# A change to a kernel

A Trainium2 kernel in raw Bass. Each change is traced through the code before it is run; then its result is given, and at the end why.

## The inputs

From the reference program:

~~~python
kernel_name = 'mk_decoder_postln_d1_seqx_r8_c9b5de'
~~~

The reference program's inputs, by name, type and shape:

~~~text
x: float32 [2, 512, 128]
ctx_1024: float32 [2, 32, 128]
L0_attn_Wq: float32 [128, 128]
L0_attn_bq: float32 [128]
L0_attn_Wk: float32 [128, 128]
L0_attn_bk: float32 [128]
L0_attn_Wv: float32 [128, 128]
L0_attn_bv: float32 [128]
L0_attn_Wo: float32 [128, 128]
L0_attn_bo: float32 [128]
L0_attn_rel_key: float32 [256, 8]
L0_xattn_ln_g: float32 [128]
L0_xattn_ln_b: float32 [128]
L0_xattn_Wq: float32 [128, 1024]
L0_xattn_Wkv: float32 [128, 2048]
L0_xattn_Wm: float32 [128, 1024]
L0_xattn_Wo: float32 [1024, 128]
L0_xattn_bo: float32 [128]
L0_ffn_wg: float32 [128, 8]
L0_ffn_W: float32 [8, 128, 128]
L0_ffn_b: float32 [8, 128]
~~~

## The kernel

This version passes the check below. Parts that the changes do not touch are left out, as marked.

~~~python
from contextlib import ExitStack
import concourse.bass as bass
from concourse import mybir
from concourse.alu_op_type import AluOpType as ALU
F32 = mybir.dt.float32
BF16 = mybir.dt.bfloat16
ACT = mybir.ActivationFunctionType
AX = mybir.AxisListType
P = 128
NB, S, E = 2, 512, 128
T = S // P
EPS = 1e-5
NEG = -1e30
H, HD, REL = 16, 8, 256
QI = P // H
GI = 32
GT = GI // QI
G = S // GI
WIN = S - QI
TW = WIN + GI
SCALE_A = HD ** -0.5
def chunks(g):
    return -(-GI * (g + 1) // P)
TR0 = [sum(chunks(k) for k in range(g)) for g in range(G + 1)]
NTR = TR0[G]
assert NTR % 4 == 0
XD, M = 64, 32
NP = 8
KEYS = S + M
KH = KEYS // 2
NU = NP * T
SCALE_B = XD ** -0.5
NE, CAP = 8, NB * S // 8
EXPERT_BANKS = (0, 2, 6)
TT = NB * T
PREP_1 = (1, 3, 5, 7)
WO_0, LN_0, APPLY_0, LN_1, APPLY_1, XN_0 = 17, 18, 20, 21, 23, 24
PIECES_0 = (25, 26, 27, 28)
LNS = ((0, "attention"), (0, "inner"), (1, "attention"), (1, "inner"), (0, "memories"), (1, "memories"))
LN_BEGIN, LN = 2 * T + 1, 3 * T + 1
N_LOADS_A, N_LOADS_B = 8, 9
def decoder_layer(nc, x, ctx, wq, bq, wk, bk, wv, bv, wo, bo, rel, ln_g, ln_b, xwq, xwkv, xwm, xwo, xbo,
                  wg, we, be, out):
    with ExitStack() as stack:
        def sb(name, shape, dt=F32):
            return stack.enter_context(nc.sbuf_tensor(name, shape, dt))
        def sem(name):
            return stack.enter_context(nc.semaphore(name))
# ... lines 49 to 51 left out
        before = sb("before", [P, P], BF16)
# ... lines 53 to 90 left out
        x2 = sb("x2", [P, TT, E])
        w_pair = [sb(f"w_pair{k}", [P, 4, P]) for k in range(2)]
        xnT = [sb(f"xnT{b}", [P, S]) for b in range(NB)]
        q_pair = [sb(f"q_pair{k}", [P, S]) for k in range(2)]
        k_head = [[sb(f"k_head{k}{h}", [P, KEYS]) for h in range(2)] for k in range(2)]
        v_pair = [sb(f"v_pair{k}", [P, T, P]) for k in range(2)]
        vm_pair = [sb(f"vm_pair{k}", [M, P]) for k in range(2)]
        prob_b = [sb(f"prob_b{h}", [P, KEYS]) for h in range(2)]
        stat_b = sb("stat_b", [P, 3, 2])
        probT_b = [sb(f"probT_b{h}", [P, T, P]) for h in range(2)]
        probTm = sb("probTm", [M, 2, P])
        outT_b = sb("outT_b", [P, NP, S])
        x2T = sb("x2T", [P, TT * P])
        lg = sb("lg", [P, TT, NE])
# ... lines 105 to 112 left out
        q_scratch = nc.dram_tensor("q_scratch", (NB, P, S), F32, kind="Internal").ap()
        bank = stack.enter_context(nc.psum_tensor("bank", [P, 8, 512], F32))
# ... lines 115 to 117 left out
        g_const, v_set, pe_set, a_set = sem("g_const"), sem("v_set"), sem("pe_set"), sem("a_set")
# ... lines 119 to 125 left out
        pe_pj, a_pj, v_pj = sem("pe_proj"), sem("a_proj"), sem("v_proj")
        pe_sb, v_maxb, a_expb, v_rcb, v_nb, g_nb = sem("pe_scores_b"), sem("v_max_b"), sem("a_exp_b"), sem("v_recip_b"), sem("v_norm_b"), sem("g_norm_b")
        pe_trb, v_evb, v_evm, a_evb, pe_pvb, a_ob = sem("pe_transposed_b"), sem("v_evac_b"), sem("v_evac_mem"), sem("a_evac_b"), sem("pe_pv_b"), sem("a_out_b")
# ... lines 129 to 135 left out
        def stand_alone(eng, name):
            eng.sem_inc(passed[name])
        block = stack.enter_context(nc.Block())
        @block.sync
        def _(sp):
# ... lines 141 to 156 left out
            def load_pair(p, k):
                for j, src in enumerate((xwq[:, bass.ds(p * P, P)], xwkv[:, bass.ds(p * P, P)],
                                         xwkv[:, bass.ds(p * P + NP * P, P)], xwm[:, bass.ds(p * P, P)])):
                    sp.dma_start(w_pair[k][:, j, :], src).then_inc(ld_pair[k], 16)
            load_pair(0, 0)
            load_pair(1, 1)
            for b in range(NB):
                with sp.Fori(1 - b, NP // 2) as r:
                    for k in range(2):
                        sp.wait_ge(pe_pj, r * 8 + (b * 4 * NP + 4 * (k - 1)))
                        load_pair(r * 2 + k, k)
            for n in range(TT // 4):
# ... lines 169 to 172 left out
        def _(pool):
            def masked(out, base, mult, pattern, op, fill, n):
                pool.wait_ge(g_const, n)
                pool.affine_select(out=out, in_=out, compare_op=op, fill=fill, base=base, pattern=pattern,
                                   channel_multiplier=mult).then_inc(g_const, 1)
            pool.memset(ident[:], 0.0).then_inc(g_const, 1)
            masked(ident[:], 0, 1, [[-1, P]], ALU.not_equal, 1.0, 1)
            pool.memset(head_mask[:], 1.0).then_inc(g_const, 1)
            masked(head_mask[:], 0, 1, [[-HD, H]], ALU.is_ge, 0.0, 3)
            masked(head_mask[:], HD - 1, -1, [[HD, H]], ALU.is_ge, 0.0, 4)
            pool.memset(toep[:], 0.0).then_inc(g_const, 1)
            masked(toep[:], WIN - QI * HD, 1, [[-1, TW]], ALU.is_ge, NEG, 6)
            for k in range(2):
                pool.memset(q_pos[k][:], 0.0).then_inc(g_const, 1)
            pool.memset(ones_row[:], 1.0).then_inc(g_const, 1)
            for k in range(2):
                masked(q_pos[k][:].rearrange("p (t i) h -> p t i h", i=QI), -QI * HD, 1,
                       [[0, GT], [-1, QI], [0, H]], ALU.not_equal, 1.0, 9)
            pool.memset(power[:], -0.5).then_inc(g_const, 1)
            pool.memset(ones_bf[:], 1.0).then_inc(g_const, 1)
            pool.memset(before[:], 1.0).then_inc(g_const, 1)
            masked(before[:], -1, -1, [[1, P]], ALU.is_ge, 0.0, 15)
            pool.iota(rank[:], [[-1, NE]], base=NE, channel_multiplier=0, allow_small_or_imprecise_dtypes=True).then_inc(g_const, 1)
            def build(gg):
                k, b, g = gg % 2, gg // G, gg % G
                if g == 0:
                    pool.wait_ge(a_prep, b + 1)
                if gg >= 2:
                    pool.wait_ge(pe_sa, GT * (gg - 1))
                cols = qT[b][:, GI * g:GI * (g + 1)].unsqueeze(2).broadcast_to([P, GI, H])
                pool.tensor_tensor(q_heads[k][:], cols, head_mask[:].unsqueeze(1).broadcast_to([P, GI, H]),
                                   ALU.mult).then_inc(g_build, 1)
                if g == 0:
                    pool.wait_ge(sc_r, 16 * QI * (b + 1))
                if b > 0:
                    pool.wait_ge(g_build, 2 * gg + 1)
                n = QI * HD
                part = slice(n * b, n * (b + 1))
                rep = q_rep[part, :, GI * g:GI * (g + 1)].rearrange("p h (t i) -> p t i h", i=QI)
                pick = head_mask[part, QI * b:QI * (b + 1)].unsqueeze(1).unsqueeze(3).broadcast_to([n, GT, QI, H])
                pool.tensor_tensor(q_pos[k][0:n].rearrange("p (t i) h -> p t i h", i=QI), rep, pick,
                                   ALU.mult).then_inc(g_build, 1)
                if b > 0:
                    pool.wait_ge(g_build, 2 * gg + 2)
            def rsqrt(n):
                pool.wait_ge(v_ln, LN * n + LN_BEGIN)
                pool.tensor_tensor(rstd[:, 0:T], var_eps[:, 0:T], power[:, 0:T], ALU.pow).then_inc(g_pow, 1)
            def normalise(u):
                pool.wait_ge(v_rcb, u * 2 + 2)
                stand_alone(pool, "pool")
                pool.tensor_scalar(prob_b[1][:], prob_b[1][:], stat_b[:, 2, 1:2], 1.0, ALU.mult,
                                   ALU.mult).then_inc(g_nb, 1)
            for gg in range(NB * G):
                if gg == LN_0 + 3:
                    rsqrt(0)
                if gg == LN_1 + 3:
                    rsqrt(1)
                build(gg)
            for u in range(3):
                normalise(u)
                if u:
                    rsqrt(u + 1)
            with pool.Fori(3, NU + 2) as u:
                normalise(u)
            rsqrt(4)
            with pool.Fori(NU + 2, NB * NU) as u:
                normalise(u)
            rsqrt(5)
            pool.wait_ge(v_lnf, 2 * TT + 1)
            pool.tensor_tensor(rstd[:], var_eps[:], power[:], ALU.pow).then_inc(g_powf, 1)
        @block.scalar
        def _(act):
            def copy(out, in_, done):
                act.activation(out, in_, ACT.Copy).then_inc(done, 1)
            act.dma_start(wo_sb[:], wo).then_inc(ld_b, 16)
            act.dma_start(xwo_sb[:], xwo.rearrange("(c p) n -> p c n", p=P)).then_inc(ld_b, 16)
# ... lines 249 to 257 left out
            copy(rel_ext[:, REL:2 * REL], r_cols, a_set)
            act.activation(rel_ext[:, 0:REL], r_cols[:, 0:1].broadcast_to([HD, REL]), ACT.Copy).then_inc(a_set, 1)
            rest = TW + QI - 2 * REL
            act.activation(rel_ext[:, 2 * REL:], r_cols[:, REL - 1:REL].broadcast_to([HD, rest]), ACT.Copy).then_inc(a_set, 1)
            act.wait_ge(a_set, 3)
            act.wait_ge(g_const, 10)
# ... lines 264 to 270 left out
            def prep_q(b, n):
                act.wait_ge(pe_prep, 4 * b + 2)
                act.activation(qT[b][:], bank[:, n, :], ACT.Identity, bias=bcols[:, 4:5],
                               scale=SCALE_A).then_inc(a_prep, 1)
            def xn_evac(b):
                act.wait_ge(pe_xn, b + 1)
                act.activation(xnT[b][:], bank[:, 7, :], ACT.Identity, bias=bcols[:, 3:4],
                               scale=bcols[:, 2:3]).then_inc(a_xn, 1)
            def exp_a(gg, t):
                act.wait_ge(v_maxa, GT * gg + t + 1)
                n = GI * (gg % G + 1)
                act.activation(prob_a[gg % 2][:, t, 0:n], bank[:, t, 0:n], ACT.Exp,
                               bias=stat_a[:, 0, gg % 2, t:t + 1], scale=1.0,
                               accum_out=stat_a[:, 1, gg % 2, t:t + 1]).then_inc(a_expa, 1)
            def piece(pg, k, j):
                if j == 3:
                    return
                act.wait_ge(pe_pj, pg * 4 + (j + 1))
                if j == 0:
                    act.activation(q_pair[k][:], bank[:, 7, :], ACT.Copy, scale=SCALE_B).then_inc(a_pj, 1)
                if j == 1:
                    copy(k_head[k][0][0:XD, 0:S], bank[0:XD, 7, :], a_pj)
                if j == 2:
                    for h in range(2):
                        part = slice(XD * h, XD * (h + 1))
                        copy(k_head[k][h][part, S:KEYS], bank[part, 7, 0:M], a_pj)
                    copy(vm_pair[k][:], bank[0:M, 7, P:2 * P], a_pj)
            def exp_b(u, h):
                act.wait_ge(v_maxb, u * 2 + (h + 1))
                act.activation(prob_b[h][:].rearrange("p (c n) -> p c n", c=2), bank[:, 2 * h:2 * h + 2, 0:KH],
                               ACT.Exp, bias=stat_b[:, 0, h:h + 1], scale=1.0,
                               accum_out=stat_b[:, 1, h:h + 1]).then_inc(a_expb, 1)
            act.wait_ge(v_set, 1)
            prep_q(0, 4)
            for t in range(GT):
                exp_a(0, t)
            for gg in range(NB * G):
# ... lines 308 to 312 left out
                if gg in PIECES_0:
                    piece(0, 0, PIECES_0.index(gg))
                if gg + 1 < NB * G:
                    exp_a(gg + 1, 0)
                for t in range(GT):
                    if gg + 1 < NB * G and t < GT - 1:
                        exp_a(gg + 1, t + 1)
                    if gg == NB * G - 1 and t < 2:
                        exp_b(0, t)
                    n = gg // G * NTR + TR0[gg % G] + t
                    if t < chunks(gg % G) and n % 2 == 1:
                        rows_n = min(P, GI * (gg % G + 1) - P * t)
                        act.wait_ge(pe_tra, n + 1)
                        copy(probT_a[0:rows_n, t, :], bank[0:rows_n, 5, :], a_eva)
            def unit(pg, k, it, slot=None):
                u = pg * 4 + it
                last = slot == NB * NU - 1
                if not last:
                    exp_b(u + 1, 0)
                act.wait_ge(pe_trb, u * 2 + 2)
                copy(probT_b[1][:], bank[:, 5, :].rearrange("p (c n) -> p c n", n=P), a_evb)
                if not last:
                    exp_b(u + 1, 1)
                if slot == 3:
                    xn_evac(1)
                act.wait_ge(pe_pvb, u + 1)
                p = slot // T % NP if slot is not None else pg - pg_row[0]
                copy(outT_b[:, bass.ds(p, 1), it * P:(it + 1) * P], bank[:, 6, 0:P].unsqueeze(1), a_ob)
                if slot is None or slot < NB * NU - T:
                    piece(pg + 1, 1 - k, it)
            pg_row = [0]
            for b in range(NB):
# ... lines 345 to 360 left out
        def _(pe):
            def transpose_to(out, in_, k=P):
                return pe.transpose(out, in_, ident[0:k, 0:k])
            def add_bias(n, row):
                return pe.matmul(bank[:, n, :], ones_row[:], rows[:, row, :].unsqueeze(1).broadcast_to([1, T, E]),
                                 start=False, stop=True, skip_group_check=True)
# ... lines 367 to 371 left out
            def setup_rest():
                pe.wait_ge(ld_b, 16 * N_LOADS_B)
                for c in range(2):
                    for e in range(4):
                        last = transpose_to(bank[:, 1 + c, e * E:(e + 1) * E], we_sb[:, 4 * c + e, :])
                    last.then_inc(pe_set, 1)
                transpose_to(bank[:, 3, 0:NB * M], ctx_sb[:], NB * M).then_inc(pe_set, 1)
            setup_rest()
            pe.wait_ge(v_set, 6)
            pe.wait_ge(a_set, 6)
            def prep_x(b):
                pe.wait_ge(ld_x[b], 16)
                for t in range(T):
                    last = transpose_to(bank[:, 7, t * P:(t + 1) * P], x_sb[b][:, t, :])
                last.then_inc(pe_prep, 1)
            def prep(b, j, n):
                if j < 2:
                    pe.matmul(bank[:, n, :], wqkv[:, j, :], xT[:], start=True, stop=True).then_inc(pe_prep, 1)
                else:
                    for t in range(T):
                        pe.matmul(bank[:, n, t * E:(t + 1) * E], xT[:, t * P:(t + 1) * P], wqkv[:, 2, :],
                                  start=(t == 0), stop=False, skip_group_check=True)
                    add_bias(n, 0).then_inc(pe_prep, 1)
            def scores_a(gg, t):
# ... lines 396 to 408 left out
                pe.matmul(bank[:, t, 0:n], q_pos[gg % 2][:, tile, :], toep[:, first:first + n],
                          start=False, stop=True).then_inc(pe_sa, 1)
            def evacuated(n):
                pe.wait_ge((v_eva, a_eva)[n % 2], n // 2 + 1)
# ... lines 413 to 442 left out
            def wo_a(b):
                pe.wait_ge(v_oa, 2 * G * (b + 1))
                for t in range(T):
                    pe.matmul(bank[:, 7, t * E:(t + 1) * E], outT_a[b][:, t * P:(t + 1) * P], wo_sb[:],
                              start=(t == 0), stop=False, skip_group_check=True)
                add_bias(7, 1).then_inc(pe_wo, 1)
            def xn_transposes(b):
                pe.wait_ge(v_ln, LN * (2 * b + 2))
                for t in range(T):
                    last = transpose_to(bank[:, 7, t * P:(t + 1) * P], x1n[:, t, :])
                last.then_inc(pe_xn, 1)
            def piece(pg, k, row, j):
                first = isinstance(pg, int) and pg == 0
                if j == 0:
                    if not first:
                        pe.wait_ge(v_pj, pg * 2)
                    pe.wait_ge(ld_pair[k], pg * 32 + (2 - k) * 32)
                    pe.matmul(bank[:, 7, :], w_pair[k][:, 0, :], xnT[row][:], start=True, stop=True).then_inc(pe_pj, 1)
                if j == 1:
                    pe.wait_ge(a_pj, pg * 5 + 1)
                    pe.matmul(bank[:, 7, :], w_pair[k][:, 1, :], xnT[row][:], start=True, stop=True).then_inc(pe_pj, 1)
                if j == 2:
                    memories = ctxT[:, row * M:(row + 1) * M]
                    pe.wait_ge(a_pj, pg * 5 + 2)
                    pe.wait_ge(v_pj, pg * 2 + 1)
                    pe.matmul(bank[:, 7, 0:M], w_pair[k][:, 3, :], memories, start=True, stop=True)
                    pe.matmul(bank[0:M, 7, P:2 * P], memories, w_pair[k][:, 3, :], start=True,
                              stop=True).then_inc(pe_pj, 1)
                if j == 3:
                    pe.wait_ge(a_pj, pg * 5 + 5)
                    for t in range(T):
                        last = pe.matmul(bank[:, 7, t * P:(t + 1) * P], xnT[row][:, t * P:(t + 1) * P],
                                         w_pair[k][:, 2, :], start=True, stop=True)
                    last.then_inc(pe_pj, 1)
            def scores_b(pg, k, it, h):
                if it == 0 and h == 0:
                    pe.wait_ge(a_pj, pg * 5 + 5)
                    pe.wait_ge(v_pj, pg * 2 + 1)
                for c in range(2):
                    last = pe.matmul(bank[:, 2 * h + c, 0:KH], q_pair[k][:, it * P:(it + 1) * P],
                                     k_head[k][h][:, c * KH:(c + 1) * KH], start=True, stop=True)
                last.then_inc(pe_sb, 1)
            pe.wait_ge(v_set, 6)
            pe.wait_ge(a_set, 6)
            prep_x(0)
            pe.wait_ge(v_prep, 1)
# ... lines 489 to 528 left out
            def wo_b(pairs, tiles):
                for p in pairs:
                    for t in tiles:
                        pe.matmul(bank[:, 7, t * E:(t + 1) * E], outT_b[:, p, t * P:(t + 1) * P],
                                  xwo_sb[:, p, :], start=(p == 0 and t == 0), stop=False, skip_group_check=True)
            def unit(pg, k, row, it, slot=None):
                u = pg * 4 + it
                for h in range(2):
                    if slot == 0 and h == 0:
                        evacuated(NB * NTR - 2)
                        evacuated(NB * NTR - 1)
                        pe.wait_ge(v_oa, 2 * NB * G)
                    pe.wait_ge((v_nb, g_nb)[h], u + 1)
                    if h == 0 and slot != 0:
                        pe.wait_ge(a_ob, u)
                    stand_alone(pe, "pe")
                    for c in range(T):
                        transpose_to(bank[:, 4 + h, c * P:(c + 1) * P], prob_b[h][:, c * P:(c + 1) * P])
                    transpose_to(bank[0:M, 6, h * P:(h + 1) * P], prob_b[h][:, S:KEYS]).then_inc(pe_trb, 1)
                    if it < T - 1:
                        scores_b(pg, k, it + 1, h)
                    elif slot != NB * NU - 1:
                        scores_b(pg + 1, 1 - k, 0, h)
                    if slot == 0 and h == 0:
                        pe.wait_ge(v_pj, 2)
                        wo_a(1)
                    if slot == NU and h == 0:
                        pe.wait_ge(v_pj, NP * 2 + 2)
                        wo_b(range(NP), range(T))
                        add_bias(7, 2).then_inc(pe_wob, 1)
                if slot == 0:
                    pe.wait_ge(v_za, 2)
                if slot == 3:
                    pe.wait_ge(a_pj, 10)
                    xn_transposes(1)
                    pe.wait_ge(a_xn, 2)
                if slot == NU:
                    pe.wait_ge(v_zb, 1)
                if slot is None or slot < NB * NU - T:
                    piece(pg + 1, 1 - k, (slot + T) // NU if slot is not None else row, it)
                elif it > 0:
                    wo_b(range(NP - 1), (it - 1, ))
                pe.wait_ge(v_evb, u + 1)
                pe.wait_ge(v_evm, u + 1)
                pe.wait_ge(a_evb, u + 1)
                if it == 0:
                    pe.wait_ge(v_pj, pg * 2 + 2)
                for c in range(T + 1):
                    for h in range(2):
                        half = slice(XD * h, XD * (h + 1))
                        if c < T:
                            vals, probs = v_pair[k][:, c, half], probT_b[h][:, c, :]
                        else:
                            vals, probs = vm_pair[k][:, half], probTm[:, h, :]
                        last = pe.matmul(bank[half, 6, 0:P], vals, probs, start=(c == 0), stop=(c == T),
                                         tile_position=(0, XD * h))
                last.then_inc(pe_pvb, 1)
            for b in range(NB):
                for it in range(T):
                    unit(b * NP, 0, b, it, b * NU + it)
                with pe.Fori(0, NP // 2 - 1) as r:
                    for k in (1, 0):
                        for it in range(T):
# ... lines 592 to 594 left out
            wo_b(range(NP - 1), (T - 1, ))
            pe.wait_ge(a_ob, NB * NU)
            wo_b((NP - 1, ), range(T))
            add_bias(7, 2).then_inc(pe_wob, 1)
# ... lines 599 to 614 left out
            pe.matmul(bank[:, 3, 0:TT * NE], before[:], chosen_bf[:].rearrange("p t e -> p (t e)"),
                      start=False, stop=True, skip_group_check=True).then_inc(pe_m, 1)
            pe.wait_ge(v_m, 11)
            pe.wait_ge(v_zb, NB)
# ... lines 619 to 623 left out
            for t in range(TT):
# ... lines 625 to 631 left out
                pe.matmul(bank[:, 4 + t % 2, 0:E], coefT[:, t * P:(t + 1) * P], be_sb[:], start=True,
                          stop=True).then_inc(pe_y, 1)
        @block.vector
        def _(dve):
            dve.wait_ge(ld_a, 16 * N_LOADS_A)
            dve.tensor_scalar(bcols[:, 4:5], bcols[:, 0:1], SCALE_A, None, ALU.mult).then_inc(v_set, 1)
            dve.wait_ge(g_const, 5)
            dve.tensor_reduce(quad_mask[:], head_mask[:].rearrange("p (c q) -> p q c", q=4), AX.X,
                              ALU.add).then_inc(v_set, 1)
            for k in range(2):
                dve.memset(k_head[k][0][XD:, :], 0.0).then_inc(v_set, 1)
                dve.memset(k_head[k][1][0:XD, :], 0.0).then_inc(v_set, 1)
            dve.wait_ge(v_set, 6)
            def prep_x(b):
                dve.wait_ge(pe_prep, b * 4 + 1)
                dve.tensor_copy(xT[:], bank[:, 7, :]).then_inc(v_prep, 1)
            def prep_k(b, n):
                dve.wait_ge(pe_prep, b * 4 + 3)
                dve.tensor_scalar(kT[b][:], bank[:, n, :], bcols[:, 1:2], None, ALU.add).then_inc(v_prep, 1)
            def prep_v(b, n):
                dve.wait_ge(pe_prep, b * 4 + 4)
                dve.tensor_copy(v_sb[b][:], bank[:, n, :].rearrange("p (t e) -> p t e", e=E)).then_inc(v_prep, 1)
            def max_a(gg, t):
                dve.wait_ge(pe_sa, GT * gg + t + 1)
                dve.tensor_reduce(stat_a[:, 0, gg % 2, t:t + 1], bank[:, t, 0:GI * (gg % G + 1)], AX.X, ALU.max,
                                  negate=True).then_inc(v_maxa, 1)
            def normalise_a(gg, t):
                dve.wait_ge(a_expa, GT * gg + t + 1)
                dve.reciprocal(stat_a[:, 2, gg % 2, t:t + 1], stat_a[:, 1, gg % 2, t:t + 1]).then_inc(v_rca, 1)
                dve.wait_ge(v_rca, GT * gg + t + 1)
                row = prob_a[gg % 2][:, t, 0:GI * (gg % G + 1)]
                dve.tensor_scalar(row, row, stat_a[:, 2, gg % 2, t:t + 1], None, ALU.mult).then_inc(v_na, 1)
            def ln_begin(i, src):
                v0 = LN * i
                for t in range(T):
                    dve.bn_stats(stats[:, t, :], src[:, t, :]).then_inc(v_ln, 1)
                for t in range(T):
                    dve.wait_ge(v_ln, v0 + t + 1)
                    dve.bn_aggr(moments[:, t, :], stats[:, t, :]).then_inc(v_ln, 1)
                dve.wait_ge(v_ln, v0 + 2 * T)
                dve.tensor_scalar(var_eps[:, 0:T], moments[:, 0:T, 1], EPS, None, ALU.add).then_inc(v_ln, 1)
            def ln_apply(i, src, out):
                dve.wait_ge(g_pow, i + 1)
                for t in range(T):
                    dve.tensor_scalar(out[:, t, :], src[:, t, :], moments[:, t, 0:1], rstd[:, t:t + 1],
                                      ALU.subtract, ALU.mult).then_inc(v_ln, 1)
                dve.wait_ge(v_ln, LN * (i + 1))
            def row_tiles(tile, b):
                return tile[:, b * T:(b + 1) * T, :]
            def residual_a(b):
                dve.wait_ge(pe_wo, b + 1)
                dve.tensor_tensor(row_tiles(z, b), bank[:, 7, :].rearrange("p (t e) -> p t e", e=E), x_sb[b][:],
                                  ALU.add).then_inc(v_za, 1)
                dve.wait_ge(v_za, b + 1)
            def residual_b(b):
                dve.wait_ge(pe_wob, b + 1)
                dve.tensor_tensor(row_tiles(z, b), bank[:, 7, :].rearrange("p (t e) -> p t e", e=E), x1[b][:],
                                  ALU.add).then_inc(v_zb, 1)
                dve.wait_ge(v_zb, b + 1)
            def piece(pg, k, j):
                if j == 1:
                    dve.wait_ge(pe_pj, pg * 4 + 2)
                    dve.tensor_copy(k_head[k][1][XD:P, 0:S], bank[XD:P, 7, :]).then_inc(v_pj, 1)
                if j == 3:
                    dve.wait_ge(pe_pj, pg * 4 + 4)
                    dve.tensor_copy(v_pair[k][:], bank[:, 7, :].rearrange("p (t n) -> p t n", n=P)).then_inc(v_pj, 1)
            def max_b(u, h):
                dve.wait_ge(pe_sb, u * 2 + (h + 1))
                dve.tensor_reduce(stat_b[:, 0, h:h + 1], bank[:, 2 * h:2 * h + 2, 0:KH], AX.XY, ALU.max,
                                  negate=True).then_inc(v_maxb, 1)
            def recip_b(u, h):
                dve.wait_ge(a_expb, u * 2 + (h + 1))
                dve.reciprocal(stat_b[:, 2, h:h + 1], stat_b[:, 1, h:h + 1]).then_inc(v_rcb, 1)
                if h == 0:
                    dve.wait_ge(v_rcb, u * 2 + 1)
                    stand_alone(dve, "dve")
                    dve.tensor_scalar(prob_b[0][:], prob_b[0][:], stat_b[:, 2, 0:1], None, ALU.mult).then_inc(v_nb, 1)
            prep_x(0)
            prep_k(0, 5)
            prep_v(0, 6)
# ... lines 712 to 715 left out
            for gg in range(NB * G):
# ... lines 717 to 730 left out
                    ln_begin(1, x1[0])
                if gg == APPLY_1:
                    ln_apply(1, x1[0], x1n)
                if gg in PIECES_0:
                    piece(0, 0, PIECES_0.index(gg))
                if gg + 1 < NB * G:
                    max_a(gg + 1, 0)
                else:
                    max_b(0, 0)
                for t in range(GT):
                    if gg + 1 < NB * G and t < GT - 1:
                        max_a(gg + 1, t + 1)
                    n = b * NTR + TR0[g] + t
# ... lines 744 to 749 left out
                    elif t == 0:
                        max_b(0, 1)
                    elif t < 3:
                        recip_b(0, t - 1)
                dve.wait_ge(pe_pva, gg + 1)
                dve.tensor_tensor(o_masked[:], bank[:, 6, 0:P].rearrange("p (i q) -> p i q", q=4),
                                  quad_mask[:].unsqueeze(1).broadcast_to([P, GI, 4]), ALU.mult).then_inc(v_oa, 1)
                dve.wait_ge(v_oa, 2 * gg + 1)
                dve.tensor_reduce(outT_a[b][:, GI * g:GI * (g + 1)], o_masked[:], AX.X, ALU.add).then_inc(v_oa, 1)
            def unit(pg, k, it, slot=None):
                u = pg * 4 + it
                last = slot == NB * NU - 1
                dve.wait_ge(pe_trb, u * 2 + 1)
                dve.tensor_copy(probT_b[0][:], bank[:, 4, :].rearrange("p (c n) -> p c n", n=P)).then_inc(v_evb, 1)
                if not last:
                    max_b(u + 1, 0)
                if slot == 0:
                    residual_a(1)
                if slot == NU:
                    residual_b(0)
                dve.wait_ge(pe_trb, u * 2 + 2)
                dve.tensor_copy(probTm[:], bank[0:M, 6, 0:2 * P].rearrange("p (h n) -> p h n", n=P)).then_inc(v_evm, 1)
                if not last:
                    recip_b(u + 1, 0)
                    max_b(u + 1, 1)
                if slot is None or slot < NB * NU - T:
                    piece(pg + 1, 1 - k, it)
                if not last:
                    recip_b(u + 1, 1)
                if slot == 0:
                    ln_begin(2, row_tiles(z, 1))
                if slot == 1:
                    ln_apply(2, row_tiles(z, 1), x1[1])
                    ln_begin(3, x1[1])
                if slot == 2:
                    ln_apply(3, x1[1], x1n)
                if slot == NU:
                    ln_begin(4, row_tiles(z, 0))
                if slot == NU + 2:
                    ln_apply(4, row_tiles(z, 0), row_tiles(x2, 0))
# ... lines 790 to 801 left out
            def step(ins, n):
                ins.then_inc(v_m, 1)
                dve.wait_ge(v_m, n)
            def over_experts(col):
                return tok[:, col, :].unsqueeze(2).broadcast_to([P, TT, NE])
# ... lines 807 to 823 left out
            dve.wait_ge(v_gate, 2)
            dve.tensor_tensor(tok[:, 3, :], tok[:, 1, :], tok[:, 2, :], ALU.mult).then_inc(v_gate, 1)
            dve.wait_ge(v_gate, 3)
            dve.wait_ge(pe_m, 3)
# ... lines 828 to 849 left out
            dve.wait_ge(v_lnf, 2 * TT)
            dve.tensor_scalar(var_eps[:], moments[:, :, 1], EPS, None, ALU.add).then_inc(v_lnf, 1)
            dve.wait_ge(g_powf, 1)
            for t in range(TT):
                dve.tensor_scalar(y_out[:, t, :], z[:, t, :], moments[:, t, 0:1], rstd[:, t:t + 1],
                                  ALU.subtract, ALU.mult).then_inc(v_lnf, 1)
_INS = ['x', 'ctx_1024', 'L0_attn_Wq', 'L0_attn_bq', 'L0_attn_Wk', 'L0_attn_bk', 'L0_attn_Wv', 'L0_attn_bv',
        'L0_attn_Wo', 'L0_attn_bo', 'L0_attn_rel_key', 'L0_xattn_ln_g', 'L0_xattn_ln_b', 'L0_xattn_Wq',
        'L0_xattn_Wkv', 'L0_xattn_Wm', 'L0_xattn_Wo', 'L0_xattn_bo', 'L0_ffn_wg', 'L0_ffn_W', 'L0_ffn_b']
def kernel(**inputs):
# ... lines 860 to 864 left out
    for name in _INS:
        a = np.ascontiguousarray(inputs[name])
        arrays[f"in_{name}"] = a
        args.append(nc.dram_tensor(f"in_{name}", a.shape, mybir.dt.from_np(a.dtype), kind="ExternalInput").ap())
    out = nc.dram_tensor("out_x", (NB, S, E), F32, kind="ExternalOutput").ap()
# ... lines 870 to 872 left out
~~~

## The check

Each version is built for the chip and then run in the instruction-level simulator with its race detector on. The run must end, and the outputs must be finite and agree with the reference within bounds. A version can fail by a data race, a semaphore race, a deadlock, NaN or inf, wrong values, a read of memory that it has not written, or a refusal by the build. The simulator fills memory that was never written with NaN and refuses most reads of bytes that still belong to an earlier tile.

## Change 1, to the kernel above

~~~diff
--- before.py
+++ after.py
@@ -3,6 +3,7 @@
 from concourse import mybir
 from concourse.alu_op_type import AluOpType as ALU
 F32 = mybir.dt.float32
+F32R = mybir.dt.float32r
 BF16 = mybir.dt.bfloat16
 ACT = mybir.ActivationFunctionType
 AX = mybir.AxisListType
@@ -39,6 +40,11 @@
 LNS = ((0, "attention"), (0, "inner"), (1, "attention"), (1, "inner"), (0, "memories"), (1, "memories"))
 LN_BEGIN, LN = 2 * T + 1, 3 * T + 1
 N_LOADS_A, N_LOADS_B = 8, 9
+OWN = (slice(0, XD), slice(XD, 2 * XD))
+OTHER = OWN[::-1]
+TOKENS = (slice(0, S), slice(M, KEYS))
+MEMORIES = (slice(S, KEYS), slice(0, M))
+A_PJ, V_PJ = 11, 6
 def decoder_layer(nc, x, ctx, wq, bq, wk, bk, wv, bv, wo, bo, rel, ln_g, ln_b, xwq, xwkv, xwm, xwo, xbo,
                   wg, we, be, out):
     with ExitStack() as stack:
@@ -91,14 +97,15 @@
         x2 = sb("x2", [P, TT, E])
         w_pair = [sb(f"w_pair{k}", [P, 4, P]) for k in range(2)]
         xnT = [sb(f"xnT{b}", [P, S]) for b in range(NB)]
-        q_pair = [sb(f"q_pair{k}", [P, S]) for k in range(2)]
-        k_head = [[sb(f"k_head{k}{h}", [P, KEYS]) for h in range(2)] for k in range(2)]
+        q_high = [sb(f"q_high{k}", [P, 2, S], F32R) for k in range(2)]
+        q_low = [sb(f"q_low{k}", [P, 2, S], F32R) for k in range(2)]
+        k_split = [sb(f"k_split{k}", [P, 2, KEYS], F32R) for k in range(2)]
         v_pair = [sb(f"v_pair{k}", [P, T, P]) for k in range(2)]
-        vm_pair = [sb(f"vm_pair{k}", [M, P]) for k in range(2)]
-        prob_b = [sb(f"prob_b{h}", [P, KEYS]) for h in range(2)]
+        vm_pair = [sb(f"vm_pair{k}", [2 * M, P]) for k in range(2)]
+        prob_b = sb("prob_b", [P, 2, KEYS])
         stat_b = sb("stat_b", [P, 3, 2])
         probT_b = [sb(f"probT_b{h}", [P, T, P]) for h in range(2)]
-        probTm = sb("probTm", [M, 2, P])
+        probTm = sb("probTm", [2 * M, P])
         outT_b = sb("outT_b", [P, NP, S])
         x2T = sb("x2T", [P, TT * P])
         lg = sb("lg", [P, TT, NE])
@@ -220,7 +227,7 @@
             def normalise(u):
                 pool.wait_ge(v_rcb, u * 2 + 2)
                 stand_alone(pool, "pool")
-                pool.tensor_scalar(prob_b[1][:], prob_b[1][:], stat_b[:, 2, 1:2], 1.0, ALU.mult,
+                pool.tensor_scalar(prob_b[:, 1, :], prob_b[:, 1, :], stat_b[:, 2, 1:2], 1.0, ALU.mult,
                                    ALU.mult).then_inc(g_nb, 1)
             for gg in range(NB * G):
                 if gg == LN_0 + 3:
@@ -283,24 +290,28 @@
                                bias=stat_a[:, 0, gg % 2, t:t + 1], scale=1.0,
                                accum_out=stat_a[:, 1, gg % 2, t:t + 1]).then_inc(a_expa, 1)
             def piece(pg, k, j):
-                if j == 3:
-                    return
                 act.wait_ge(pe_pj, pg * 4 + (j + 1))
                 if j == 0:
-                    act.activation(q_pair[k][:], bank[:, 7, :], ACT.Copy, scale=SCALE_B).then_inc(a_pj, 1)
+                    for to in (OWN, OTHER):
+                        for h in range(2):
+                            act.activation(q_high[k][to[h], h, :], bank[OWN[h], 7, :], ACT.Copy,
+                                           scale=SCALE_B).then_inc(a_pj, 1)
                 if j == 1:
-                    copy(k_head[k][0][0:XD, 0:S], bank[0:XD, 7, :], a_pj)
+                    for h in range(2):
+                        copy(k_split[k][OWN[h], h, TOKENS[h]], bank[OWN[h], 7, :], a_pj)
                 if j == 2:
                     for h in range(2):
-                        part = slice(XD * h, XD * (h + 1))
-                        copy(k_head[k][h][part, S:KEYS], bank[part, 7, 0:M], a_pj)
-                    copy(vm_pair[k][:], bank[0:M, 7, P:2 * P], a_pj)
+                        copy(k_split[k][OWN[h], h, MEMORIES[h]], bank[OWN[h], 7, 0:M], a_pj)
+                    for h in range(2):
+                        copy(vm_pair[k][M * h:M * (h + 1), OWN[h]], bank[0:M, 7, P + XD * h:P + XD * (h + 1)], a_pj)
+                if j == 3:
+                    copy(v_pair[k][:], bank[:, 7, :].rearrange("p (t n) -> p t n", n=P), a_pj)
             def exp_b(u, h):
                 act.wait_ge(v_maxb, u * 2 + (h + 1))
-                act.activation(prob_b[h][:].rearrange("p (c n) -> p c n", c=2), bank[:, 2 * h:2 * h + 2, 0:KH],
+                act.activation(prob_b[:, h, :].rearrange("p (c n) -> p c n", c=2), bank[:, 2 * h:2 * h + 2, 0:KH],
                                ACT.Exp, bias=stat_b[:, 0, h:h + 1], scale=1.0,
                                accum_out=stat_b[:, 1, h:h + 1]).then_inc(a_expb, 1)
-            act.wait_ge(v_set, 1)
+            act.wait_ge(v_set, 8)
             prep_q(0, 4)
             for t in range(GT):
                 exp_a(0, t)
@@ -377,7 +388,7 @@
                     last.then_inc(pe_set, 1)
                 transpose_to(bank[:, 3, 0:NB * M], ctx_sb[:], NB * M).then_inc(pe_set, 1)
             setup_rest()
-            pe.wait_ge(v_set, 6)
+            pe.wait_ge(v_set, 8)
             pe.wait_ge(a_set, 6)
             def prep_x(b):
                 pe.wait_ge(ld_x[b], 16)
@@ -455,34 +466,37 @@
                 first = isinstance(pg, int) and pg == 0
                 if j == 0:
                     if not first:
-                        pe.wait_ge(v_pj, pg * 2)
+                        pe.wait_ge(a_pj, pg * A_PJ)
                     pe.wait_ge(ld_pair[k], pg * 32 + (2 - k) * 32)
                     pe.matmul(bank[:, 7, :], w_pair[k][:, 0, :], xnT[row][:], start=True, stop=True).then_inc(pe_pj, 1)
                 if j == 1:
-                    pe.wait_ge(a_pj, pg * 5 + 1)
+                    pe.wait_ge(a_pj, pg * A_PJ + 4)
+                    pe.wait_ge(v_pj, pg * V_PJ + 2)
                     pe.matmul(bank[:, 7, :], w_pair[k][:, 1, :], xnT[row][:], start=True, stop=True).then_inc(pe_pj, 1)
                 if j == 2:
                     memories = ctxT[:, row * M:(row + 1) * M]
-                    pe.wait_ge(a_pj, pg * 5 + 2)
-                    pe.wait_ge(v_pj, pg * 2 + 1)
+                    pe.wait_ge(a_pj, pg * A_PJ + 6)
+                    pe.wait_ge(v_pj, pg * V_PJ + 4)
                     pe.matmul(bank[:, 7, 0:M], w_pair[k][:, 3, :], memories, start=True, stop=True)
                     pe.matmul(bank[0:M, 7, P:2 * P], memories, w_pair[k][:, 3, :], start=True,
                               stop=True).then_inc(pe_pj, 1)
                 if j == 3:
-                    pe.wait_ge(a_pj, pg * 5 + 5)
+                    pe.wait_ge(a_pj, pg * A_PJ + 10)
+                    pe.wait_ge(v_pj, pg * V_PJ + 6)
                     for t in range(T):
                         last = pe.matmul(bank[:, 7, t * P:(t + 1) * P], xnT[row][:, t * P:(t + 1) * P],
                                          w_pair[k][:, 2, :], start=True, stop=True)
                     last.then_inc(pe_pj, 1)
             def scores_b(pg, k, it, h):
                 if it == 0 and h == 0:
-                    pe.wait_ge(a_pj, pg * 5 + 5)
-                    pe.wait_ge(v_pj, pg * 2 + 1)
+                    pe.wait_ge(a_pj, pg * A_PJ + 10)
+                    pe.wait_ge(v_pj, pg * V_PJ + 6)
                 for c in range(2):
-                    last = pe.matmul(bank[:, 2 * h + c, 0:KH], q_pair[k][:, it * P:(it + 1) * P],
-                                     k_head[k][h][:, c * KH:(c + 1) * KH], start=True, stop=True)
+                    for q in (q_high, q_low):
+                        last = pe.matmul(bank[:, 2 * h + c, 0:KH], q[k][:, h, it * P:(it + 1) * P],
+                                         k_split[k][:, h, c * KH:(c + 1) * KH], start=(q is q_high), stop=(q is q_low))
                 last.then_inc(pe_sb, 1)
-            pe.wait_ge(v_set, 6)
+            pe.wait_ge(v_set, 8)
             pe.wait_ge(a_set, 6)
             prep_x(0)
             pe.wait_ge(v_prep, 1)
@@ -539,27 +553,30 @@
                         evacuated(NB * NTR - 1)
                         pe.wait_ge(v_oa, 2 * NB * G)
                     pe.wait_ge((v_nb, g_nb)[h], u + 1)
-                    if h == 0 and slot != 0:
+                    if h == 1 and slot != 0:
                         pe.wait_ge(a_ob, u)
                     stand_alone(pe, "pe")
                     for c in range(T):
-                        transpose_to(bank[:, 4 + h, c * P:(c + 1) * P], prob_b[h][:, c * P:(c + 1) * P])
-                    transpose_to(bank[0:M, 6, h * P:(h + 1) * P], prob_b[h][:, S:KEYS]).then_inc(pe_trb, 1)
+                        last = transpose_to(bank[:, 4 + h, c * P:(c + 1) * P], prob_b[:, h, TOKENS[h].start + c * P:TOKENS[h].start + (c + 1) * P])
+                    if h == 1:
+                        last = transpose_to(bank[0:2 * M, 6, P:2 * P], prob_b[:].rearrange("p h n -> p (h n)")[:, S:S + 2 * M])
+                    last.then_inc(pe_trb, 1)
                     if it < T - 1:
                         scores_b(pg, k, it + 1, h)
                     elif slot != NB * NU - 1:
                         scores_b(pg + 1, 1 - k, 0, h)
                     if slot == 0 and h == 0:
-                        pe.wait_ge(v_pj, 2)
+                        pe.wait_ge(a_pj, A_PJ)
                         wo_a(1)
                     if slot == NU and h == 0:
-                        pe.wait_ge(v_pj, NP * 2 + 2)
+                        pe.wait_ge(a_pj, (NP + 1) * A_PJ)
                         wo_b(range(NP), range(T))
                         add_bias(7, 2).then_inc(pe_wob, 1)
                 if slot == 0:
                     pe.wait_ge(v_za, 2)
                 if slot == 3:
-                    pe.wait_ge(a_pj, 10)
+                    pe.wait_ge(a_pj, A_PJ + 10)
+                    pe.wait_ge(v_pj, V_PJ + 6)
                     xn_transposes(1)
                     pe.wait_ge(a_xn, 2)
                 if slot == NU:
@@ -572,16 +589,12 @@
                 pe.wait_ge(v_evm, u + 1)
                 pe.wait_ge(a_evb, u + 1)
                 if it == 0:
-                    pe.wait_ge(v_pj, pg * 2 + 2)
-                for c in range(T + 1):
+                    pe.wait_ge(a_pj, pg * A_PJ + A_PJ)
+                pe.matmul(bank[:, 6, 0:P], vm_pair[k][:], probTm[:], start=True, stop=False, skip_group_check=True)
+                for c in range(T):
                     for h in range(2):
-                        half = slice(XD * h, XD * (h + 1))
-                        if c < T:
-                            vals, probs = v_pair[k][:, c, half], probT_b[h][:, c, :]
-                        else:
-                            vals, probs = vm_pair[k][:, half], probTm[:, h, :]
-                        last = pe.matmul(bank[half, 6, 0:P], vals, probs, start=(c == 0), stop=(c == T),
-                                         tile_position=(0, XD * h))
+                        last = pe.matmul(bank[OWN[h], 6, 0:P], v_pair[k][:, c, OWN[h]], probT_b[h][:, c, :],
+                                         start=False, stop=(c == T - 1), tile_position=(0, XD * h), skip_group_check=True)
                 last.then_inc(pe_pvb, 1)
             for b in range(NB):
                 for it in range(T):
@@ -639,9 +652,9 @@
             dve.tensor_reduce(quad_mask[:], head_mask[:].rearrange("p (c q) -> p q c", q=4), AX.X,
                               ALU.add).then_inc(v_set, 1)
             for k in range(2):
-                dve.memset(k_head[k][0][XD:, :], 0.0).then_inc(v_set, 1)
-                dve.memset(k_head[k][1][0:XD, :], 0.0).then_inc(v_set, 1)
-            dve.wait_ge(v_set, 6)
+                for h in range(2):
+                    dve.memset(q_low[k][OTHER[h], h, :].bitcast(F32), 0.0).then_inc(v_set, 1)
+                dve.memset(vm_pair[k][:], 0.0).then_inc(v_set, 1)
             def prep_x(b):
                 dve.wait_ge(pe_prep, b * 4 + 1)
                 dve.tensor_copy(xT[:], bank[:, 7, :]).then_inc(v_prep, 1)
@@ -689,12 +702,16 @@
                                   ALU.add).then_inc(v_zb, 1)
                 dve.wait_ge(v_zb, b + 1)
             def piece(pg, k, j):
-                if j == 1:
-                    dve.wait_ge(pe_pj, pg * 4 + 2)
-                    dve.tensor_copy(k_head[k][1][XD:P, 0:S], bank[XD:P, 7, :]).then_inc(v_pj, 1)
-                if j == 3:
-                    dve.wait_ge(pe_pj, pg * 4 + 4)
-                    dve.tensor_copy(v_pair[k][:], bank[:, 7, :].rearrange("p (t n) -> p t n", n=P)).then_inc(v_pj, 1)
+                dve.wait_ge(a_pj, pg * A_PJ + (4, 6, 10)[j])
+                for h in range(2):
+                    if j == 0:
+                        dve.scalar_tensor_tensor(out=q_low[k][OWN[h], h, :], in0=bank[OWN[h], 7, :], scalar=SCALE_B,
+                                                 in1=q_high[k][OWN[h], h, :].bitcast(F32), op0=ALU.mult,
+                                                 op1=ALU.subtract).then_inc(v_pj, 1)
+                    else:
+                        keys, cols = (TOKENS, MEMORIES)[j - 1][h], (S, M)[j - 1]
+                        dve.tensor_tensor(k_split[k][OTHER[h], h, keys], bank[OWN[h], 7, 0:cols],
+                                          k_split[k][OWN[h], h, keys].bitcast(F32), ALU.subtract).then_inc(v_pj, 1)
             def max_b(u, h):
                 dve.wait_ge(pe_sb, u * 2 + (h + 1))
                 dve.tensor_reduce(stat_b[:, 0, h:h + 1], bank[:, 2 * h:2 * h + 2, 0:KH], AX.XY, ALU.max,
@@ -705,7 +722,7 @@
                 if h == 0:
                     dve.wait_ge(v_rcb, u * 2 + 1)
                     stand_alone(dve, "dve")
-                    dve.tensor_scalar(prob_b[0][:], prob_b[0][:], stat_b[:, 2, 0:1], None, ALU.mult).then_inc(v_nb, 1)
+                    dve.tensor_scalar(prob_b[:, 0, :], prob_b[:, 0, :], stat_b[:, 2, 0:1], None, ALU.mult).then_inc(v_nb, 1)
             prep_x(0)
             prep_k(0, 5)
             prep_v(0, 6)
@@ -731,8 +748,8 @@
                     ln_begin(1, x1[0])
                 if gg == APPLY_1:
                     ln_apply(1, x1[0], x1n)
-                if gg in PIECES_0:
-                    piece(0, 0, PIECES_0.index(gg))
+                if gg in PIECES_0[1:]:
+                    piece(0, 0, PIECES_0.index(gg) - 1)
                 if gg + 1 < NB * G:
                     max_a(gg + 1, 0)
                 else:
@@ -759,22 +776,24 @@
             def unit(pg, k, it, slot=None):
                 u = pg * 4 + it
                 last = slot == NB * NU - 1
+                projects = slot is None or slot < NB * NU - T
+                if projects and it == 3:
+                    piece(pg + 1, 1 - k, 2)
                 dve.wait_ge(pe_trb, u * 2 + 1)
                 dve.tensor_copy(probT_b[0][:], bank[:, 4, :].rearrange("p (c n) -> p c n", n=P)).then_inc(v_evb, 1)
                 if not last:
                     max_b(u + 1, 0)
+                if projects and it in (1, 2):
+                    piece(pg + 1, 1 - k, it - 1)
                 if slot == 0:
                     residual_a(1)
                 if slot == NU:
                     residual_b(0)
                 dve.wait_ge(pe_trb, u * 2 + 2)
-                dve.tensor_copy(probTm[:], bank[0:M, 6, 0:2 * P].rearrange("p (h n) -> p h n", n=P)).then_inc(v_evm, 1)
+                dve.tensor_copy(probTm[:], bank[0:2 * M, 6, P:2 * P]).then_inc(v_evm, 1)
                 if not last:
                     recip_b(u + 1, 0)
                     max_b(u + 1, 1)
-                if slot is None or slot < NB * NU - T:
-                    piece(pg + 1, 1 - k, it)
-                if not last:
                     recip_b(u + 1, 1)
                 if slot == 0:
                     ln_begin(2, row_tiles(z, 1))
~~~

### Trace

1. The diff, in order.
 - Constants: F32R, OWN/OTHER halves (0:64, 64:128), TOKENS (0:512, 32:544), MEMORIES (512:544, 0:32), A_PJ=11, V_PJ=6.
 - Buffers: q_high, q_low, k_split replace q_pair, k_head. vm_pair becomes [64,128], prob_b becomes one [128,2,544] tile, probTm becomes [64,128].
 - Pool: normalise takes prob_b[:,1,:].
 - Scalar: piece makes 4+2+4+1 increments of a_pj; exp_b takes the new view; v_set wait 8.
 - PE: piece and scores_b waits and operands; a_ob wait moved to h==1; one joint memory transpose at h==1; bank 7 waits; the PV group starts with the memory matmul.
 - Vector: memsets, a removed v_set wait, piece as residual writers (v_pj 6 per group), new piece positions, probTm copy.

2. v_set. bcols 1, quad_mask 2, then per k two q_low memsets and one vm_pair memset: 2+6=8, matching the waits. The removed `dve.wait_ge(v_set, 6)` also ordered quad_mask before its DVE reader. DVE still waits `pe_prep`, whose producer follows PE's `wait_ge(v_set, 8)`, so quad_mask is complete by then. ACT's wait of 8 puts the vm_pair zeroing before ACT's partial copies.

3. Score algebra. For h=0, k_split rows 0:64 hold the rounded keys and 64:128 the remainder; q_high holds the rounded query in both halves, q_low the query remainder in 0:64 and zero in 64:128. The two matmuls sum qh·kh + qh·kl + ql·kh. Every byte is written: for h=1 columns 32:544 and 0:32 cover 544. Each chunk of 272 columns fits a bank, with start on q_high and stop on q_low. Both operands are F32R. The residual instructions have one PSUM and one SBUF input, which the vector engine takes; their SBUF input starts on its own half, and output on the other half starts at 0 or 64.

4. Projection semaphores. Group 0: ACT j=0 brings a_pj to 4, j=1 to 6, j=2 to 10, j=3 to 11. DVE waits 4, 6, 10 and brings v_pj to 2, 4, 6. PE j=1 waits 4 and 2, j=2 waits 6 and 4, j=3 waits 10 and 6. At gg=26 DVE runs piece index 0 before max_a, so PE's j=1 is fed. Inside units, DVE runs index 0 at it=1, 1 at it=2, 2 at the head of it=3; PE's j=1,2,3 stand at it=1,2,3. ACT's j=0 at the end of it=0 supplies the first. No cycle shows. At slot 3, a_pj 21 and v_pj 12 clear bank 7 of group 1's j=2 data before xn_transposes. DVE supplies 12 at the head of that unit. At the last group, projects is false on all engines alike.

5. Bank 7 readers. ACT and DVE both read it, but DVE waits for ACT's last count of that piece, and PE waits for both before overwriting. The v_pair copy by ACT is covered by a_pj pg·11+11 before PV and before the next j=0.

6. PV. vm_pair rows 0:32 carry head 0 in columns 0:64, rows 32:64 head 1 in 64:128, the rest zero. probTm rows match, because flat columns 512:576 of prob_b are head 0's 512:544 followed by head 1's 0:32. The first matmul has start=True across all quadrants; the later ones add. That clears bank 6's bits, but the Trainium skill's PSUM page says only bits, not data, are cleared, and `v_evm` has already passed. Arithmetic closes.

7. The moved a_ob wait. The h==0 transposes now write only bank 4, whose last reader is covered by v_evb in the previous unit. Bank 6 is first written at h==1, after `pe.wait_ge(a_ob, u)`. The earlier PV reads of probT_b precede the new transposes, and the Trainium skill's TensorE page states MATMULs complete in program order. Closed.

8. Who may overwrite prob_b while the joint transpose reads it? That transpose reads `prob_b[:].rearrange("p h n -> p (h n)")[:, S:S + 2 * M]`, thus head 0's columns 512:544, but it is issued under `if h == 1:`. Formerly head 0's tail was read in the h==0 pass.
 Take u=0. PE in h=0: four transposes of head 0, pe_trb becomes 1, then `scores_b(pg, k, it + 1, h)` brings pe_sb to 3, then wo_a(1). Only then comes h=1: it waits g_nb 1, then transposes, and pe_trb becomes 2.
 DVE unit 0: waits pe_trb 1, copies probT_b[0], then max_b(1,0): waits pe_sb 3 and makes v_maxb 3.
 ACT unit 0: `exp_b(u + 1, 0)` is issued first, waits only v_maxb 3, and writes prob_b[:,0,0:544]. ACT's `act.wait_ge(pe_trb, u * 2 + 2)` comes after it.

9. Is there some other edge from the joint transpose to that exp? The increment of pe_sb 3 precedes the transpose on PE, so completion order says nothing in the needed direction. DVE reaches max_b(1,0) before its own `pe_trb, u * 2 + 2` wait. In the other direction, the transpose waits g_nb u+1 and a_ob u, neither of which follows exp_b(1,0). So the read of head 0's tail and the write of the next unit's exponentials are unordered. In a middle unit, u=9: pe_sb 21 frees exp_b(10,0) before pe_trb 20 exists; same hole. Only the last unit, with no next exp, is free of it. At slot 0, wo_a(1) sits between, so the overwrite may well come first and feed unnormalised probabilities of another query tile into the memory part.

10. Remaining places. Head 1's part is safe: exp_b(u+1,1) follows ACT's wait for pe_trb 2u+2. The normalisation of head 0 for u is seen through v_nb u+1 in the h=0 pass before. The omitted lines cannot insert an order inside the printed unit bodies.

11. Weighing. Counts, algebra and bank use close; the joint memory transpose against exp_b(u+1, 0) on prob_b[:,0,512:544] does not, on any schedule, from the first unit. Wrong values would be its consequence, but an unordered pair is what the race detector should meet first. The forecast is a data race.

Verdict before the run: it fails with a data race (chance of passing: 4 in 100).

### Result

The version failed with a data race.

~~~text
RaceCondition: Single-core race (core 0)
WRITE(prob_b) without proper synchronization with prior op READ(prob_b) which is PE instruction #972, but this WRITE is only synchronized with PE instructions through #962.
Prior Instruction I-2847 :  PE Matmult out=[dt.float32@bank_set+3200:[[4096, 64], [1, 128]]] in=[dt.float32@ident_set:[[128, 128], [1, 128]], dt.float32@prob_b_set+512:[[1088, 128], [1, 64]]] start_tensor_calc=True stop_tensor_calc=True is_transpose=True tile_size=(128, 64) tile_position=(0, 0)  update:S[pe_transposed_b]++1
Current Instruction I-789 : ACT Activation wait:S[v_max_b]>=3 out=[dt.float32@prob_b_set:[[1088, 128], [1, 544]], dt.float32@stat_b_set+2:[[6, 128], [1, 1]]] in=[dt.float32@bank_set:[[4096, 128], [512, 2], [1, 272]], dt.float32@stat_b_set:[[6, 128], [1, 1]], 1, 0] func=ActivationFunctionType.Exp  update:S[a_exp_b]++1
~~~

## Trying a fix

Step 8 found it: PE #972, I-2847, reads 64 columns from prob_b+512 and raises pe_transposed_b; I-789 is exp_b(1, 0), waiting only v_max_b>=3, synchronised through #962. ACT's existing pe_trb wait must precede this exponential, which keeps the joint transpose.

~~~diff
--- before.py
+++ after.py
@@ -339,7 +339,7 @@
                 u = pg * 4 + it
                 last = slot == NB * NU - 1
+                act.wait_ge(pe_trb, u * 2 + 2)
                 if not last:
                     exp_b(u + 1, 0)
-                act.wait_ge(pe_trb, u * 2 + 2)
                 copy(probT_b[1][:], bank[:, 5, :].rearrange("p (c n) -> p c n", n=P), a_evb)
                 if not last:
~~~

The wait for pe_trb 2u+2 now precedes the write in every unit, with no count changed. The joint transpose needs v_nb and g_nb u+1 and a_ob u, all supplied from earlier exponentials and units, so no cycle appears. At slot NU, wo_b precedes the moved a_ob wait, but a_pj (NP+1)*A_PJ follows the last outT_b copy on ACT. A hidden fault in the rounded operands or bank 6 accumulation remains the main risk. Chance of passing: 84 in 100.

The patched version passed the check.

The pass confirms that ACT's `pe_trb` wait, placed before `exp_b(u + 1, 0)`, orders that write after the joint transpose; the patched version was not run on a chip. It cures the fault and keeps the whole change. It gives up the overlap of that Exp with the h==1 transposes. Moving DVE's `max_b(u + 1, 0)` after its own `pe_trb, u * 2 + 2` wait would also serve by the printed code; that variant was not run.

## Why change 1 failed

The rule comes from the code and the message: an overwrite by another engine needs a wait that covers the last read. In the passing kernel, head 0's tail was transposed in the h==0 pass before the next unit's scores, so the chain from `scores_b` through `max_b` to `exp_b` protected it.

A chip can be harmed too: the Trainium skill's overview says engines are ordered only by semaphores.

The trace in hindsight. The forecast was right, and steps 8 and 9 decided it. One slip, in step 3: of the residual instructions it says "output on the other half", but the query residual writes `q_low[k][OWN[h], h, :]`, its own half; only the key residuals write `OTHER[h]`. Step 7 leaves out `wo_b` at slot NU, which now reads `outT_b` before the moved `a_ob` wait; `pe.wait_ge(a_pj, (NP + 1) * A_PJ)` covers it, since ACT makes that count after its copy of unit 31. The pass of the patched version, which leaves the split scores, projection waits, memory matmul and moved `a_ob` wait as they were, agrees in the simulator with what steps 2 to 7 conclude.

To carry over. When a change merges two reads and issues them later, check whether the next writer of the earlier-read bytes still waits, directly or through a chain, for an increment that follows the new read.
